# A change to a kernel

A Trainium2 kernel in raw Bass. Each change is traced through the code before it is run; then its result is given, and at the end why.

## The inputs

From the reference program:

~~~python
kernel_name = 'mk_sandwich_d2_jaxref_r8_55eb37'
~~~

The reference program's inputs, by name, type and shape:

~~~text
L0_attn_x: float32 [2, 1024, 256]
L0_attn_wq: float32 [256, 256]
L0_attn_wk: float32 [256, 64]
L0_attn_wv: float32 [256, 64]
L0_attn_wo: float32 [256, 256]
L0_ffn_W_fc: float32 [1024, 256]
L0_ffn_W_proj: float32 [256, 1024]
L1_attn_W_in: float32 [256, 1216]
L1_attn_W_out: float32 [512, 256]
L1_attn_dt_bias: float32 [64]
L1_attn_A_log: float32 [64]
L1_attn_D_param: float32 [64]
L1_attn_B_bias: float32 [64, 64]
L1_attn_C_bias: float32 [64, 64]
L1_attn_rope_freqs: float32 [64, 32]
L1_attn_norm_w: float32 [512]
L1_ffn_factors: float32 [8, 256, 256]
L1_ffn_bias: float32 [256]
~~~

## The kernel

This version passes the check below. Parts that the changes do not touch are left out, as marked.

~~~python
from contextlib import ExitStack
import numpy as np
import concourse.bass as bass
from concourse import mybir
F32 = mybir.dt.float32
BF16 = mybir.dt.bfloat16
ALU = mybir.AluOpType
ACT = mybir.ActivationFunctionType
AX = mybir.AxisListType.X
P = 128
BLOCKS = 4
ARENA = 43392
C = 256
KC = C // P
EPS_LN = 1e-5
H0, G0, D0, WIN = 16, 4, 16, 32
HPG = H0 // G0
SPLIT = 6 * D0
# ... lines 19 to 24 stand in the diff
HEADS, HD, NS = 64, 8, 64
DI = HEADS * HD
ROT = NS // 2
EPS_SS = 1e-6
Q = 64
# ... lines 30 to 36 stand in the diff
        n = i + 1
        if n <= 4:
            nh = 4 // n
# ... lines 40 to 77 left out
        self.region, self.used = region, 0
    def take(self, *shape, dt=F32, parts=P):
        n = int(np.prod(shape))
        words = n if dt == F32 else (n + 1) // 2
        flat = self.region[0:parts, self.used:self.used + words]
        self.used += words
        if dt != F32:
            flat = flat.bitcast(dt)
        assert self.used <= self.region.shape[1], self.used
        if len(shape) == 1:
            return flat
        names = "abcdef"[:len(shape)]
        return flat.rearrange(f"p ({' '.join(names)}) -> p {' '.join(names)}", **dict(zip(names, shape)))
def build(nc, x, wq, wk, wv, wo, w_fc, w_proj, w_in, w_out, dt_bias, a_log, d_param, b_bias, c_bias, freqs, norm_w,
          factors, bias, ident_d, cos_d, sin_d, masks_d, reset_d, pick_d, spread_d, steps_d, heads_d, out):
    NB, T, _ = x.shape
    NT = T // P
# ... lines 95 to 98 left out
    with ctx:
        def sb(name, shape, dt=F32):
            return ctx.enter_context(nc.sbuf_tensor(name, shape, dt))
        def sem(name):
            return ctx.enter_context(nc.semaphore(name))
        PS = ctx.enter_context(nc.psum_tensor("PS", [P, 8, 512], F32))
        def psb(bank, n=1):
            return PS[:, bank, :].bitcast(BF16)
        ident = sb("ident", [P, P])
# ... lines 108 to 115 left out
        w_in_s = sb("w_in_s", [P, KC, 2 * DI + 3 * NS])
# ... lines 117 to 120 left out
        dtb = sb("dtb", [P, HEADS])
        dpar = sb("dpar", [P, HEADS])
        rate = sb("rate", [P, 1])
# ... lines 124 to 126 left out
        X = sb("X", [P, NT, C])
        S = sb("S", [P, NT, C])
        XN = S
        XT = sb("XT", [P, KC, T])
        bst = sb("bst", [P, NT, 6])
        mv = sb("mv", [P, NT, 2])
        var = sb("var", [P, 2 * NT])
        power = sb("power", [P, 2 * NT])
        rstd = sb("rstd", [P, 2 * NT])
# ... lines 136 to 140 left out
        arena = Arena(region)
# ... lines 142 to 173 left out
        arena = Arena(region)
# ... lines 175 to 183 left out
        onesc = sbl("onesc", [P, 1])
        touch = sbl("touch", [P, 1])
        gs = sbl("gs", [P, NT])
        arena = Arena(region)
        arena.used = spare_at
# ... lines 189 to 193 left out
        arena.used = attention_used
        XF = arena.take(NT, C)
        arena.used = attention_used
        TW = arena.take(2, 2048)
# ... lines 198 to 203 left out
        ternary_used = arena.used
        setup_used = attention_used + 4096
        arena = Arena(region)
        XS = arena.take(NT, DI)
        XV = arena.take(4, T)
        XW = arena.take(NT, DI)
        ELT = arena.take(NT, HEADS)
        CD = arena.take(PAIRS, T // Q)
# ... lines 212 to 231 stand in the diff
        arena.used = shared
        T1 = arena.take(2, T)
        T2 = arena.take(2, T)
        PB1 = arena.take(2, T)
        PB2 = arena.take(T)
        PC1 = arena.take(2, T)
        PC2 = arena.take(T)
        BT = arena.take(2, NT, P)
        DD = arena.take(2, T)
# ... lines 241 to 244 left out
        arena.used = max(arena.used, setup_used, prep_used)
# ... lines 246 to 249 left out
        NL = arena.take(HEADS, Q, dt=BF16)
# ... lines 251 to 258 left out
        arena.used = small_at
# ... lines 260 to 267 left out
        arena.used = shared
# ... lines 269 to 272 left out
        sources_d = nc.dram_tensor("sources_scratch", (HEADS, 3, T), BF16, kind="Internal").ap()
        turns_d = nc.dram_tensor("turns_scratch", (PAIRS, 3, 8, P), BF16, kind="Internal").ap()
        s_w = sem("weights_loaded")
# ... lines 276 to 280 left out
        s_rt = sem("root_ready")
# ... lines 282 to 337 left out
        s_inc = sem("in_proj_copied")
        s_ab = sem("dt_abs_ready")
        s_lg = sem("dt_log_ready")
        s_bd = sem("bc_dup_ready")
        s_bdt = sem("bc_dup_transposed")
        s_xv = sem("bc_rows_ready")
        s_dt = sem("dt_ready")
        s_dtt = sem("dt_transposed")
        s_dtc = sem("dt_t_ready")
        s_ix = sem("x_projected")
        s_xc = sem("x_projection_copied")
        s_rst = sem("reset_loaded")
        s_lh = sem("decays_ready")
        s_lp = sem("parts_ready")
        s_cum = sem("sums_of_steps_ready")
        s_ln = sem("log_steps_ready")
        s_lq = sem("source_parts_ready")
        s_lqs = sem("source_parts_stored")
        s_lc = sem("chunk_decays_masked")
        s_eh = sem("decay_exps_ready")
        s_tk = sem("decays_transposed")
        s_tkc = sem("decays_by_token_ready")
# ... lines 360 to 366 left out
        s_nl = sem("decay_weights_loaded")
        s_mv0 = sem("first_rows_loaded")
        s_mv = sem("rows_loaded")
        s_prep = sem("token_factors_ready")
        s_zm = sem("phases_ready")
        s_nz = sem("negative_turn_weights_ready")
        s_t1 = sem("sines_ready")
# ... lines 374 to 403 left out
        NLOAD = 13
# ... lines 405 to 409 left out
        def rooted(b, name):
            return b * len(ROOTS) + ROOTS.index(name) + 1
        @block.sync
        def _(sp):
# ... lines 414 to 422 left out
            ):
                sp.dma_start(dst, src, allow_slow_non_contiguous=True).then_inc(s_first, 16)
# ... lines 425 to 435 left out
            ):
                sp.dma_start(dst, src, allow_slow_non_contiguous=True).then_inc(s_w, 16)
# ... lines 438 to 453 left out
            for b in range(NB):
# ... lines 455 to 475 left out
                sp.dma_start(RST, reset_d).then_inc(s_rst, 16)
                sp.wait_ge(s_lp, b + 1)
                sp.dma_start(parts_d[:, 0:3, :], LP).then_inc(s_lps, 16)
                sp.wait_ge(s_lps, (b + 1) * 16)
# ... lines 480 to 502 stand in the diff
                        if not (last and k >= 2):
                            swap(it * 4 + k + 2, k)
# ... lines 505 to 520 left out
        def _(pool):
# ... lines 522 to 525 left out
            def loop_constants():
                pool.wait_ge(s_qxt, NT)
                pool.wait_ge(s_w, 16 * NLOAD)
# ... lines 529 to 614 left out
            def root(b, name, dst, lo=0, hi=NT):
                pool.wait_ge(s_va, rooted(b, name))
                nc.gpsimd.tensor_tensor(dst[:, lo:hi], var[:, lo:hi], power[:, lo:hi], ALU.pow).then_inc(s_rt, 1)
# ... lines 618 to 627 left out
            for b in range(NB):
                root(b, "att", rstd)
                for i in range(NT):
# ... lines 631 to 638 left out
                    ):
                        src = part[:, r, H0:20, :].unsqueeze(2)
# ... lines 641 to 651 left out
                root(b, "ff_b", rstd, NT - 2, NT)
                for half in range(2):
                    for k in range(1, HK):
                        pool.wait_ge(s_hq, b * 16 + half * HK + k + 1)
                        nc.gpsimd.tensor_tensor(HQ[:, 0], HQ[:, 0], HQ[:, k], ALU.add)
                        pool.drain()
                    pool.drain().then_inc(s_hs, 1)
                for half in range(2):
                    g = slice(4 * half, 4 * half + 4)
# ... lines 661 to 675 stand in the diff
                        pool.wait_ge(s_pm, at(b, n))
                        nc.gpsimd.tensor_tensor(PB1[:, r], PB1[:, r], PB2, ALU.add).then_inc(s_bb, 1)
                slots(0)
# ... lines 679 to 681 left out
                if b + 1 < NB:
                    pool.wait_ge(s_yd, (b + 1) * PAIRS)
# ... lines 684 to 688 left out
        def _(act):
# ... lines 690 to 697 left out
            nc.scalar.mul(nident[:], ident[:], -1.0).then_inc(s_wb, 1)
            weights = [w1T.rearrange("p k h -> p (k h)"), w2T.rearrange("p k c -> p (k c)")]
            def late_constants(n):
                act.wait_ge(s_wtp, n + 1)
                src = PS[:, MAX_BANKS[n % 3], :]
                if n == 0:
                    nc.scalar.copy(rows[:], src[:, 0:4 * PAIRS].rearrange("p (k r) -> p k r", k=4)).then_inc(s_wtc, 1)
# ... lines 705 to 707 left out
                    nc.scalar.copy(heads, heads_f.rearrange("p (k c) -> p k c", k=4)).then_inc(s_kc, 1)
                    act.drain()
                    act.wait_ge(s_fz, 13 * 16)
                else:
# ... lines 712 to 714 left out
                    nc.scalar.copy(weights[u // 4][:, (u % 4) * 512:(u % 4 + 1) * 512], src).then_inc(s_wtc, 1)
# ... lines 716 to 719 left out
            for b in range(NB):
                transposed_input(b, 0)
                act.wait_ge(s_one, b + 1)
                for i in range(NT + 2):
# ... lines 724 to 732 left out
                    if 0 < i <= NT:
# ... lines 734 to 738 left out
                        nc.scalar.copy(dst, SP1[:, n % 2, 0:H0, :].unsqueeze(2).to_broadcast(list(dst.shape))).then_inc(s_qxq, 1)
# ... lines 740 to 751 left out
                for step in plan:
                    kind, i = step[:2]
                    if kind == "score":
                        act.wait_ge(s_st, b * nunits + u + 1)
                        act.wait_ge(s_pv, b * nunits + max(u - 2 * G0 + 1, 0))
                        nc.scalar.activation(PB[:, u % (2 * G0), :], PS[:, 2 + u % 2, :], ACT.Exp).then_inc(s_p, 1)
# ... lines 758 to 760 left out
                    elif kind == "local2":
                        act.wait_ge(s_slu, b * NT + i + 1)
                        nc.scalar.activation(PLE[:], PL[:], ACT.Exp).then_inc(s_ple, 1)
                    elif kind == "local3":
                        act.wait_ge(s_ol, b * NT + i + 1)
                        act.wait_ge(s_ot, b * NT + max(i - 1, 0))
                        nc.scalar.copy(OL2[:, i % 2, :], PS[:, 7, :]).then_inc(s_olc, 1)
                    elif kind == "rows":
                        act.wait_ge(s_mst, b * NT + i + 1)
                        act.wait_ge(s_mr, (b * NT + i) * 48)
                        nc.scalar.copy(MS[:], psb(7)[0:3 * H0, 0:P]).then_inc(s_ms, 1)
                    elif kind == "flush":
                        act.wait_ge(s_pv, b * nunits + sum(s[0] == "score" and s[1] <= i for s in plan))
                        act.wait_ge(s_ot, b * NT + i)
                        nc.scalar.copy(OG[:], PS[:, 4, :]).then_inc(s_og, 1)
# ... lines 776 to 778 left out
                    elif kind == "out3":
                        act.wait_ge(s_wo, b * NT + i + 1)
                        nc.scalar.copy(S[:, i, :], PS[:, 7, 0:C]).then_inc(s_s, 1)
                if b == 0:
                    nc.scalar.activation(rate[64:128], alog[64:128], ACT.Exp)
                    act.drain()
                    nc.scalar.mul(rate[64:128], rate[64:128], -1.0).then_inc(s_na, 1)
                transposed_input(b, 1, 0, 4)
                for half in range(2):
# ... lines 788 to 803 left out
                    for c in range(KC):
                        act.wait_ge(s_yf, b * 4 + half * 2 + c + 1)
                        act.wait_ge(s_y, b * 4 + half * 2)
                        nc.scalar.copy(YF[:, c], PS[:, 5 + c, :]).then_inc(s_yfc, 1)
                    act.wait_ge(s_wts, 32 * half)
                    for j in range(2):
# ... lines 810 to 847 stand in the diff
                    nc.scalar.activation(T1[:, k % 2], PS[:, 0:2, :].rearrange("p k t -> p (k t)"), ACT.Sin,
                                         scale=-6.283185).then_inc(s_t1, 1)
                def spread_decays(n, k):
                    act.wait_ge(s_ss, at(b, n, 2))
                    nc.scalar.copy(DEC[:, k % 2, :, 1:16],
                                   CD[:, bass.ds(n, 1), 0:15].to_broadcast([P, 16, 15])).then_inc(s_d0, 1)
# ... lines 854 to 858 left out
                def decays(n, k):
                    act.wait_ge(s_dp, at(b, n))
                    act.wait_ge(s_mt, at(b, n, 2))
                    nc.scalar.activation(DD[:, k % 2], PS[:, 0:2, :].rearrange("p k t -> p (k t)"),
                                         ACT.Exp).then_inc(s_de, 1)
                def out_copy(n, k):
                    act.wait_ge(s_yt, at(b, n))
                    act.wait_ge(s_yi, at(b, n, 2))
                    nc.scalar.copy(YC[:, k % 2], PS[:, 6, :]).then_inc(s_yc, 1)
# ... lines 868 to 881 left out
                def slots(it, first, last):
                    for k in range(4):
                        n = it * 4 + k
                        spread_decays(n, k)
                        if not (last and k >= 2):
                            sines(n + 2, k)
                        turn_copy(n, k, 0)
                        if not (first and k == 0):
                            out_copy(n - 1, k + 3)
                        decays(n, k)
# ... lines 892 to 899 stand in the diff
                with act.Fori(1, LAST) as it:
                    slots(it, False, False)
                slots(LAST, False, True)
                out_copy(PAIRS - 1, 1)
                for i in range(NT + 2):
# ... lines 905 to 908 left out
                    if 0 < i <= NT:
# ... lines 910 to 912 left out
                        nc.scalar.activation(GQ, XS[:, n, :], ACT.Square, accum_out=gs[:, n:n + 1]).then_inc(s_sq, 1)
                        act.wait_ge(s_gt, b * NT + n + 1)
                        act.wait_ge(s_so, b * NT + max(n - 1, 0))
                        nc.scalar.copy(GT[:, n % 2], PS[:, 2 + n % 2, :].rearrange("p (k t) -> p k t", k=4)).then_inc(s_gtc, 1)
                    if i > 1:
                        n = i - 2
                        act.wait_ge(s_so, b * NT + n + 1)
                        nc.scalar.copy(S[:, n, :], PS[:, 4 + n % 2, 0:C]).then_inc(s_s, 1)
                transposed_input(b, 3)
        @block.vector
        def _(dve):
# ... lines 924 to 932 left out
            def root():
                dve.drain().then_inc(s_va, 1)
# ... lines 935 to 945 left out
            def normalized(b, name, X=X, lo=0, hi=NT):
                dve.wait_ge(s_rt, rooted(b, name))
                for i in range(lo, hi):
                    nc.vector.tensor_scalar(XN[:, i, :], X[:, i, :], mv[:, i, 0:1], rstd[:, i:i + 1], ALU.subtract,
                                            ALU.mult).then_inc(s_xn, 1)
            def added(b, name, block, lo, hi, rms=False):
                w = slice(lo, hi)
                dve.wait_ge(s_rt, rooted(b, name))
# ... lines 954 to 967 left out
            for b in range(NB):
# ... lines 969 to 973 left out
                for i in range(NT):
# ... lines 975 to 980 left out
                    bc = lambda t, a, e: t[:, i, a:e].unsqueeze(1).to_broadcast([P, 20, e - a])
# ... lines 982 to 996 left out
                for step in plan:
                    kind, i = step[:2]
                    if kind == "max":
                        _, _, h, nh, k0, nk = step
                        dve.wait_ge(s_sm, b * npieces + p + 1)
                        src = PS[:, MAX_BANKS[p % 3], 0:nh * nk * P].rearrange("p (h k) -> p h k", h=nh)
                        nc.vector.reduce_max(MB[:, h:h + nh, k0 // 4], src, AX).then_inc(s_smu, 1)
                        p += 1
                    elif kind == "local1":
# ... lines 1006 to 1009 left out
                        nc.vector.tensor_tensor(PL[:].rearrange("p (h k) -> p h k", h=H0), sl,
                                                ML[:].unsqueeze(2).to_broadcast([P, H0, WIN]), ALU.subtract).then_inc(s_slu, 1)
# ... lines 1012 to 1015 left out
                    elif kind == "split":
# ... lines 1017 to 1029 left out
                        nc.vector.tensor_tensor(MX[:, 2, :], NR[:], MX[:, 1, :], ALU.subtract).then_inc(s_mx, 1)
                        dve.drain()
                    elif kind == "out1":
                        if b == 0 and i == NT - 1:
                            dve.wait_ge(s_w, 16 * NLOAD)
# ... lines 1035 to 1048 left out
                        nc.vector.tensor_tensor(AG2[:], AG[:], AL[:], ALU.add).then_inc(s_at, 1)
# ... lines 1050 to 1053 left out
                for u in range(2 * HK):
                    if b == 0 and u == HK:
                        dve.wait_ge(s_fac, 32)
                        nc.vector.tensor_reduce(fsum[:], fac.rearrange("p k r e -> p k e r"), AX, ALU.add).then_inc(s_fs, 1)
# ... lines 1058 to 1063 stand in the diff
                    nc.vector.tensor_scalar(var[:, lo:hi], PS[:, 4, lo:hi], 1.0 / HID, EPS_FF, ALU.mult, ALU.add)
                    root()
                    moments(S, lo, hi, b * BLOCKS * NT + NT)
                    dve.wait_ge(s_rt, rooted(b, f"ffq_{half}"))
                    scaled_variance(lo, hi)
# ... lines 1069 to 1120 stand in the diff
                    dve.wait_ge(s_bb, at(b, n, 1))
                    dve.wait_ge(s_bc, at(b, n, 1))
                    dve.wait_ge(s_yt, at(b, n, 2))
                    g = lambda j: rows[:, j, bass.ds(n, 1)]
                    nc.vector.scalar_tensor_tensor(PB1[:, k % 2], XV[:, 0], g(0), T1[:, k % 2], ALU.add, ALU.mult)
                    nc.vector.scalar_tensor_tensor(PB2, XV[:, 1], g(1), T2[:, k % 2], ALU.add, ALU.mult)
                    nc.vector.scalar_tensor_tensor(PC1[:, k % 2], XV[:, 2], g(2), T1[:, k % 2], ALU.add, ALU.mult)
                    nc.vector.scalar_tensor_tensor(PC2, XV[:, 3], g(3), T2[:, k % 2], ALU.add, ALU.mult).then_inc(s_pm, 1)
                def rotated_c(n, k):
                    dve.wait_ge(s_pm, at(b, n))
                    nc.vector.tensor_tensor(PC1[:, k % 2], PC1[:, k % 2], PC2, ALU.add).then_inc(s_bc, 1)
                def mixing(n, k):
# ... lines 1133 to 1135 left out
                    nc.vector.tensor_tensor(MT[:, k % 2].rearrange("p (k t) -> p k t", k=2), PS[:, 2:4, :],
                                            DD[:, k % 2].rearrange("p (k t) -> p k t", k=2), ALU.mult).then_inc(s_mt, 1)
                    dve.wait_ge(s_zc, at(b, n))
                    dve.wait_ge(s_d0, at(b, n))
                    nc.vector.tensor_tensor_scan(SS[:, k % 2].rearrange("p e k -> p (e k)"),
                                                 DEC[:, k % 2].rearrange("p e k -> p (e k)"),
                                                 PS[:, 5, 15:271], 0.0, ALU.mult, ALU.add).then_inc(s_ss, 1)
                def pair_outputs(n):
                    dve.wait_ge(s_yi, at(b, n + 1))
                    e = ELT[:, :, bass.ds(n * 2, 4)].unsqueeze(3).to_broadcast([P, NT, 4, HD])
                    y = PS[:, 7, :].rearrange("p (y t e d) -> p y t e d", y=2, t=NT, d=HD)
                    own = XS[:, :, bass.ds(n * 16, 32)].rearrange("p t (e d) -> p t e d", d=HD)
                    d = dpar[:, bass.ds(n * 2, 4)].unsqueeze(1).unsqueeze(3).to_broadcast([P, NT, 4, HD])
                    nc.vector.tensor_tensor(YT, y[:, 0], e, ALU.mult)
                    nc.vector.tensor_tensor(own, own, d, ALU.mult)
                    dve.drain()
                    nc.vector.tensor_tensor(YT, YT, y[:, 1], ALU.add)
                    dve.drain()
                    nc.vector.tensor_tensor(own, own, YT, ALU.add).then_inc(s_yd, 2)
# ... lines 1155 to 1162 stand in the diff
                            pair_outputs(n - 3)
                slots(0, True, False)
                with dve.Fori(1, LAST) as it:
                    slots(it, False, False)
                slots(LAST, False, True)
                mixing(PAIRS - 1, 3)
                pair_outputs(PAIRS - 2)
                def gate(i):
                    dve.wait_ge(s_sz, b * NT + i + 1)
                    nc.vector.tensor_tensor(XS[:, i, :], XS[:, i, :], SZ[:, i % 2], ALU.mult).then_inc(s_gg, 1)
# ... lines 1173 to 1176 left out
                def rank_out(lo, hi):
                    for i in range(lo, hi):
                        dve.wait_ge(s_f, b * NT + i + 1)
                        nc.vector.scalar_tensor_tensor(S[:, i, :], PS[:, i % 4, 0:C], RANK ** -0.5, bias_s[:],
                                                       ALU.mult, ALU.add).then_inc(s_s, 1)
# ... lines 1182 to 1197 left out
                dve.wait_ge(s_rt, rooted(b, "gq_0"))
# ... lines 1199 to 1206 left out
                dve.wait_ge(s_rt, rooted(b, "gq_1"))
# ... lines 1208 to 1222 left out
        def _(pe):
            mm = nc.tensor.matmul
            tr = nc.tensor.transpose
            pe.wait_ge(s_first, 16 * NFIRST)
            pe.wait_ge(s_wb, 1)
            def late_constants(n):
# ... lines 1229 to 1239 left out
                for q in range(4):
                    if u < 4:
                        k, h = u // 2, (u % 2) * 4 + q
                        src = TW[:, 0, h * C + k * P:h * C + (k + 1) * P]
                    else:
                        h, k = (u - 4) * 2 + q // 2, q % 2
                        src = TW[:, 1, k * HID + h * P:k * HID + (h + 1) * P]
                    last = tr(PS[:, MAX_BANKS[n % 3], q * P:(q + 1) * P], src, ident[:])
                last.then_inc(s_wtp, 1)
            def transpose_input(b, block, lo=0, hi=NT):
                for i in range(lo, hi):
                    if block in (1, 2) and i == 1:
                        pe.wait_ge(s_s, b * BLOCKS * NT + block * NT)
                    pe.wait_ge(s_xn, b * BLOCKS * NT + block * NT + i + 1)
                    pe.wait_ge(s_xt, b * BLOCKS * NT + block * NT + max(i - 1, 0))
                    for k in range(KC):
                        last = tr(PS[:, 6 + i % 2, k * P:(k + 1) * P], XN[:, i, k * P:(k + 1) * P], ident[:])
                    last.then_inc(s_xtp, 1)
            def transposed(b, block, hi=NT):
                pe.wait_ge(s_xt, b * BLOCKS * NT + block * NT + hi)
            for b in range(NB):
                transpose_input(b, 0)
                transposed(b, 0)
                for i in range(NT + 2):
# ... lines 1264 to 1278 left out
                    if i >= 2:
                        n = i - 2
                        pe.wait_ge(s_w, 16 * NLOAD)
# ... lines 1282 to 1300 left out
                for step in plan:
# ... lines 1302 to 1326 left out
                    elif kind == "local3":
                        pe.wait_ge(s_w, 16 * NLOAD)
# ... lines 1329 to 1340 left out
                    elif kind == "rows":
                        pe.wait_ge(s_w, 16 * NLOAD)
# ... lines 1343 to 1393 left out
                for half in range(2):
# ... lines 1395 to 1413 left out
                    if half == 1:
                        pe.wait_ge(s_va, rooted(b, "ffq_0"))
# ... lines 1416 to 1419 left out
                    for j in range(2):
                        for i in range(2):
                            for c in range(KC):
                                last = tr(PS[:, (7, 5)[j], i * C + c * P:i * C + (c + 1) * P],
                                          YF[:, c, (2 * j + i) * P:(2 * j + i + 1) * P], ident[:])
                        last.then_inc(s_y, 1)
                def project_steps(i):
                    pe.wait_ge(s_inc, b * NT + max(i - 1, 0))
                    for c in range(KC):
                        last = mm(PS[:, 2 + i % 2, 0:3 * NS], XT[:, c, i * P:(i + 1) * P], w_in_s[:, c, 2 * DI:],
                                  start=c == 0, stop=c == KC - 1)
                    last.then_inc(s_in, 1)
                def project_x(i):
# ... lines 1433 to 1461 stand in the diff
                        for q in range(4):
                            last = mm(PS[32 * q:32 * q + 32, 6 + i % 2, k * P:(k + 1) * P], v,
# ... lines 1464 to 1479 stand in the diff
                    pe.wait_ge(s_de, at(b, n, 3))
                    for half in range(2):
                        z, turns = PS[:, half, :], flat(MV[0:96, bass.ds(it, 1), half * 512:(half + 1) * 512])
                        mm(z, flat(FZ[0:96, bass.ds(n, 1), :]), turns, start=True, stop=False)
                        mm(z, whole[:, 0], ones_r, start=False, stop=False)
                        mm(z, whole[:, 1], ones_r, start=False, stop=False)
                        last = mm(z, flat(NFZ[0:96, bass.ds(n, 1), :]), turns, start=False, stop=True)
                    last.then_inc(s_zm, 1)
                def decay_args(it, k, ahead):
                    n = it * 4 + k
                    if ahead:
                        pe.wait_ge(s_t1, at(b, n + 2))
# ... lines 1492 to 1506 left out
                def gram(n, k, half):
                    r = k % 2
                    if half == 0:
                        pe.wait_ge(s_w, 16 * NLOAD)
# ... lines 1511 to 1564 left out
                def slots(it, first, last_):
                    for k in range(4):
                        n = it * 4 + k
                        if not (first and k == 0):
                            outputs(n - 1, k + 3)
                        turn(n, k, 0)
                        decay_args(it, k, not (last_ and k >= 2))
                        gram(n, k, 0)
# ... lines 1573 to 1579 stand in the diff
                        elif not last_:
                            phases(it + 1, k - 1)
                        if not (first and k == 0):
                            turn_outputs(n - 1, k + 3)
                pe.wait_ge(s_nz, 1)
                pe.wait_ge(s_fz, 13 * 16)
# ... lines 1586 to 1595 stand in the diff
                    slots(it, False, False)
                slots(LAST, False, True)
                outputs(PAIRS - 1, 3)
                turn_outputs(PAIRS - 1, 3)
                pe.wait_ge(s_yd, (b + 1) * PAIRS)
# ... lines 1601 to 1630 left out
def constants(T):
# ... lines 1632 to 1643 left out
    return dict(
        ident=np.eye(P, dtype=np.float32), cos=by_tile(cos), sin=by_tile(sin), masks=masks,
# ... lines 1646 to 1678 left out
~~~

## The check

Each version is built for the chip and then run in the instruction-level simulator with its race detector on. The run must end, and the outputs must be finite and agree with the reference within bounds. A version can fail by a data race, a semaphore race, a deadlock, NaN or inf, wrong values, a read of memory that it has not written, or a refusal by the build. The simulator fills memory that was never written with NaN and refuses most reads of bytes that still belong to an earlier tile.

## Change 1, to the kernel above

~~~diff
--- before.py
+++ after.py
@@ -19,6 +19,7 @@
 NEG = -1e30
 QX_BANKS = ((0, 1, 2), (3, 6, 7))
 MAX_BANKS = (0, 1, 5)
+X_BANKS = (0, 1, 2, 3, 2, 3, 2, 3)
 EPS_FF = float(np.finfo(np.float32).eps)
 HID, GROUP = 1024, 64
 HK = HID // P
@@ -30,7 +31,7 @@
 PAIRS = HEADS // 2
 ROUND = 1.5 * 2.0 ** 23
 RANK = 8
-ROOTS = ("att", "att_a", "ff_a", "att_b", "ff_b", "ffq_0", "ffo_0", "ss_0", "ffq_1", "ffo_1", "ss_1", "bc",
+ROOTS = ("att", "att_a", "ff_a", "att_b", "ff_b", "ffq_0", "ffo_0", "ss_0", "ffq_1", "ffo_1", "ss_1", "bc_0", "bc_1",
          "gq_0", "go_0", "rk_0", "gq_1", "go_1", "rk_1", "out_0", "out_1")
 def attention_plan(NT):
     def pieces(i):
@@ -212,20 +213,22 @@
         MV = arena.take(PAIRS // 4, T, dt=BF16)
         shared = arena.used
         BCD = arena.take(NT, 3 * NS)
-        BSQ = arena.take(NT, 2 * NS)
+        DT = arena.take(NT, 2, HEADS)
         DTA = arena.take(NT, HEADS)
         DTE = arena.take(NT, HEADS)
-        WT = DTA
+        arena.used = shared + 4 * T
+        BSQ = arena.take(NT, 2 * NS)
         BN = arena.take(NT, 2 * NS)
-        DT = arena.take(NT, 2, HEADS)
         CUM = arena.take(T)
         LH = arena.take(T)
         LRES = BSQ.rearrange("p t n -> p (t n)")
         LP = arena.take(3, T, dt=BF16)
+        arena.used = shared + 10 * T
         ELH = arena.take(T)
         WH = arena.take(T)
-        LCH = DTE.rearrange("p t h -> p (t h)").rearrange("p (r k) -> p r k", r=PAIRS)
         LQ = arena.take(3, T, dt=BF16)
+        LCH = arena.take(PAIRS, T // Q)
+        WT = arena.take(NT, HEADS)
         RST = LQ.rearrange("p q t -> p (q t)").bitcast(F32)[:, 0:T]
         LN, LS = WH, CUM
         prep_used = arena.used
@@ -480,23 +483,24 @@
                 sp.wait_ge(s_fz, 13 * 16)
                 cum = parts_d[0:HEADS].rearrange("(i q) a t -> (q a) i t", q=8)
                 low = parts_d[HEADS:].rearrange("(i q) a t -> (q a) i t", q=8)
-                for lo, hi, done in ((0, 1, s_mv0), (1, PAIRS // 4, s_mv)):
+                def load_rows(lo, hi, done):
                     for q in range(3):
                         sp.dma_start(MV[32 * q:32 * q + 32, lo:hi], cum[:, lo:hi]).then_inc(done, 16)
                     sp.dma_start(MV[96:128, lo:hi], low[:, lo:hi]).then_inc(done, 16)
-                sp.wait_ge(s_lq, b + 1)
-                sp.dma_start(sources_d, LQ[64:128]).then_inc(s_lqs, 16)
-                sp.wait_ge(s_lqs, (b + 1) * 16)
-                for a in range(3):
-                    sp.dma_start(NL[64 + 16 * a:80 + 16 * a], sources_d[:, a].rearrange("h (k s) -> k h s", s=Q)
-                                 ).then_inc(s_nl, 16)
                 def swap(n, k):
                     sp.wait_ge(s_t1, at(b, n))
                     for q in range(4):
                         sp.dma_start(T2[32 * q:32 * q + 32, k % 2, :],
                                      T1[32 * (q ^ 1):32 * (q ^ 1) + 32, k % 2, :]).then_inc(s_t2[k % 2], 16)
-                sp.wait_ge(s_prep, b + 1)
+                load_rows(0, 1, s_mv0)
+                sp.wait_ge(s_lq, b + 1)
+                sp.dma_start(sources_d, LQ[64:128]).then_inc(s_lqs, 16)
                 swap(0, 0)
+                sp.wait_ge(s_lqs, (b + 1) * 16)
+                for a in range(3):
+                    sp.dma_start(NL[64 + 16 * a:80 + 16 * a], sources_d[:, a].rearrange("h (k s) -> k h s", s=Q)
+                                 ).then_inc(s_nl, 16)
+                load_rows(1, PAIRS // 4, s_mv)
                 swap(1, 1)
                 def slots(it, last):
                     for k in range(4):
@@ -661,15 +665,8 @@
                     root(b, f"ffq_{half}", rstd, g.start, g.stop)
                     root(b, f"ffo_{half}", coef, g.start, g.stop)
                     root(b, f"ss_{half}", rstd, g.start, g.stop)
-                root(b, "bc", rstd, 0, 2 * NT)
-                pool.wait_ge(s_lp, b + 1)
-                nc.gpsimd.tensor_tensor(LQ[64:128, 0], LS[64:128], onesc[64:128].to_broadcast([HEADS, T]), ALU.mult)
-                pool.drain()
-                nc.gpsimd.tensor_tensor(LS[64:128], LS[64:128], LQ[64:128, 0], ALU.subtract)
-                pool.drain()
-                nc.gpsimd.tensor_copy(LQ[64:128, 1], LS[64:128])
-                pool.drain()
-                nc.gpsimd.tensor_tensor(LQ[64:128, 2], LS[64:128], LQ[64:128, 1], ALU.subtract).then_inc(s_lq, 1)
+                for g in range(2):
+                    root(b, f"bc_{g}", rstd, NT * g, NT * g + NT)
                 def slots(it):
                     for k in range(4):
                         n, r = it * 4 + k, k % 2
@@ -810,38 +807,47 @@
                         act.wait_ge(s_y, b * 4 + half * 2 + j + 1)
                         i = half * 4 + 2 * j
                         nc.scalar.copy(S[:, i:i + 2, :].rearrange("p t c -> p (t c)"), PS[:, (7, 5)[j], :]).then_inc(s_s, 2)
+                def copy_x(i):
+                    act.wait_ge(s_ix, b * NT + i + 1)
+                    nc.scalar.copy(XS[:, i, :], PS[:, X_BANKS[i], :]).then_inc(s_xc, 1)
+                def copy_bc(i):
+                    act.wait_ge(s_bdt, b * NT + i + 1)
+                    nc.scalar.copy(XV[:, :, i * P:(i + 1) * P],
+                                   PS[:, 6 + i % 2, :].rearrange("p (k t) -> p k t", k=4)).then_inc(s_xv, 1)
                 for g in range(2):
+                    w = slice(4 * g, 4 * g + 4)
                     transposed_input(b, 2, 4 * g, 4 * g + 4)
                     for i in range(4 * g, 4 * g + 4):
                         act.wait_ge(s_in, b * NT + i + 1)
                         nc.scalar.copy(BCD[:, i, :], PS[:, 2 + i % 2, 0:3 * NS]).then_inc(s_inc, 1)
-                def copy_x(i):
-                    act.wait_ge(s_ix, b * NT + i + 1)
-                    nc.scalar.copy(XS[:, i, :], PS[:, i % 4, :]).then_inc(s_xc, 1)
-                act.wait_ge(s_ab, b + 1)
-                nc.scalar.activation(DTE, DTA, ACT.Abs)
-                act.drain()
-                nc.scalar.activation(DTE, DTE, ACT.Exp, scale=-1.0)
+                    act.wait_ge(s_ab, 2 * b + g + 1)
+                    nc.scalar.activation(DTE[:, w], DTA[:, w], ACT.Abs)
+                    act.drain()
+                    nc.scalar.activation(DTE[:, w], DTE[:, w], ACT.Exp, scale=-1.0)
+                    if g == 0:
+                        for i in range(2):
+                            copy_x(i)
                 act.drain()
                 nc.scalar.activation(DTE, DTE, ACT.Ln, bias=1.0).then_inc(s_lg, 1)
-                for i in range(3):
+                for i in (2, 3):
                     copy_x(i)
-                act.wait_ge(s_cum, b + 1)
+                act.wait_ge(s_dtt, b + 1)
                 nc.scalar.activation(LN[64:128], PS[64:128, 4:6, :].rearrange("p k t -> p (k t)"), ACT.Ln,
                                      scale=float(NS) ** -0.5).then_inc(s_ln, 1)
-                for i in range(3, NT):
+                for i in (4, 5):
                     copy_x(i)
+                for i in range(4):
+                    copy_bc(i)
+                act.wait_ge(s_cum, b + 1)
+                nc.scalar.activation(ELH[64:128], LH[64:128], ACT.Exp)
+                for i in range(4, NT - 1):
+                    copy_bc(i)
                 act.wait_ge(s_lh, b + 1)
-                nc.scalar.activation(ELH[64:128], LH[64:128], ACT.Exp)
                 nc.scalar.activation(WH[64:128], WH[64:128], ACT.Exp).then_inc(s_eh, 1)
-                for i in range(NT):
-                    act.wait_ge(s_bdt, b * NT + i + 1)
-                    nc.scalar.copy(XV[:, :, i * P:(i + 1) * P],
-                                   PS[:, 6 + i % 2, :].rearrange("p (k t) -> p k t", k=4)).then_inc(s_xv, 1)
                 act.wait_ge(s_tk, b + 1)
-                nc.scalar.copy(ELT, PS[:, 1, :].rearrange("p (t h) -> p t h", t=NT))
-                nc.scalar.activation(CD, PS[:, 3, :].rearrange("p (r k) -> p r k", r=PAIRS), ACT.Exp)
-                nc.scalar.copy(WT, PS[:, 2, :].rearrange("p (t h) -> p t h", t=NT)).then_inc(s_tkc, 1)
+                nc.scalar.copy(ELT, PS[:, 4, :].rearrange("p (t h) -> p t h", t=NT))
+                nc.scalar.copy(WT, PS[:, 2, :].rearrange("p (t h) -> p t h", t=NT))
+                nc.scalar.activation(CD, PS[:, 3, :].rearrange("p (r k) -> p r k", r=PAIRS), ACT.Exp).then_inc(s_tkc, 1)
                 def sines(n, k):
                     act.wait_ge(s_zm, at(b, n))
                     act.wait_ge(s_pm, at(b, n, 2))
@@ -892,8 +898,11 @@
                         turn_copy(n, k, 1)
                         if k % 2 == 1 and not (last and k == 3):
                             inputs(n + 1, k + 1)
-                for k in range(2):
-                    sines(k, k)
+                sines(0, 0)
+                copy_bc(NT - 1)
+                for i in (6, 7):
+                    copy_x(i)
+                sines(1, 1)
                 act.wait_ge(s_prep, b + 1)
                 inputs(0, 0)
                 slots(0, True, False)
@@ -1058,6 +1067,33 @@
                     dve.wait_ge(s_rl, b * 16 + u + 1)
                     nc.vector.tensor_tensor(hT[:, u % HK, (u // HK) * 512:(u // HK + 1) * 512], RL[:, u % 2],
                                             RL[:, u % 2], ALU.mult).then_inc(s_hh, 1)
+                def step_inputs(g):
+                    w = slice(4 * g, 4 * g + 4)
+                    dve.wait_ge(s_inc, b * NT + 4 * g + 4)
+                    nc.vector.tensor_tensor(DTA[:, w], BCD[:, w, 2 * NS:], dtb[:].unsqueeze(1).to_broadcast([P, 4, HEADS]),
+                                            ALU.add).then_inc(s_ab, 1)
+                def squares(g):
+                    w = slice(4 * g, 4 * g + 4)
+                    nc.vector.tensor_tensor(BSQ[:, w], BCD[:, w, 0:2 * NS], BCD[:, w, 0:2 * NS], ALU.mult)
+                def bc_mean_square(g):
+                    w, v = slice(4 * g, 4 * g + 4), slice(NT * g, NT * g + NT)
+                    dve.drain()
+                    nc.vector.tensor_reduce(var[:, v], BSQ[:, w].rearrange("p t (w n) -> p (t w) n", w=2), AX, ALU.add)
+                    dve.drain()
+                    nc.vector.tensor_scalar(var[:, v], var[:, v], 1.0 / NS, EPS_SS, ALU.mult, ALU.add)
+                    root()
+                def bc_normalized(g):
+                    w, v = slice(4 * g, 4 * g + 4), slice(NT * g, NT * g + NT)
+                    dve.wait_ge(s_rt, rooted(b, f"bc_{g}"))
+                    nc.vector.tensor_tensor(BN[:, w].rearrange("p t (w n) -> p t w n", w=2),
+                                            BCD[:, w, 0:2 * NS].rearrange("p t (w n) -> p t w n", w=2),
+                                            rstd[:, v].rearrange("p (t w) -> p t w", w=2).unsqueeze(3).to_broadcast([P, 4, 2, NS]),
+                                            ALU.mult).then_inc(s_bd, 1)
+                def steps_twice(g):
+                    w = slice(4 * g, 4 * g + 4)
+                    for c in range(2):
+                        last = nc.vector.scalar_tensor_tensor(DT[:, w, c], DTA[:, w], 1e-30, DTE[:, w], ALU.max, ALU.add)
+                    last.then_inc(s_dt, 1)
                 for half in range(2):
                     lo, hi = 4 * half, 4 * half + 4
                     dve.wait_ge(s_qs, b * 2 + half + 1)
@@ -1069,52 +1105,57 @@
                     added(b, f"ffo_{half}", 1, lo, hi, rms=True)
                     moments(X, lo, hi)
                     variance(lo, hi)
+                    if half == 1:
+                        step_inputs(0)
+                        squares(0)
                     normalized(b, f"ss_{half}", X, lo, hi)
-                dve.wait_ge(s_inc, (b + 1) * NT)
-                nc.vector.tensor_tensor(DTA, BCD[:, :, 2 * NS:], dtb[:].unsqueeze(1).to_broadcast([P, NT, HEADS]),
-                                        ALU.add).then_inc(s_ab, 1)
-                nc.vector.tensor_tensor(BSQ, BCD[:, :, 0:2 * NS], BCD[:, :, 0:2 * NS], ALU.mult)
-                dve.drain()
-                nc.vector.tensor_reduce(var[:, 0:2 * NT], BSQ.rearrange("p t (w n) -> p (t w) n", w=2), AX, ALU.add)
-                dve.drain()
-                nc.vector.tensor_scalar(var[:, 0:2 * NT], var[:, 0:2 * NT], 1.0 / NS, EPS_SS, ALU.mult, ALU.add)
+                bc_mean_square(0)
+                step_inputs(1)
+                squares(1)
+                bc_mean_square(1)
+                bc_normalized(0)
                 dve.wait_ge(s_lg, b + 1)
-                nc.vector.scalar_tensor_tensor(DT[:, :, 0], DTA, 1e-30, DTE, ALU.max, ALU.add)
-                nc.vector.scalar_tensor_tensor(DT[:, :, 1], DTA, 1e-30, DTE, ALU.max, ALU.add).then_inc(s_dt, 1)
-                root()
-                dve.wait_ge(s_rt, rooted(b, "bc"))
+                steps_twice(0)
+                steps_twice(1)
+                bc_normalized(1)
                 dve.wait_ge(s_dtt, b + 1)
                 dve.wait_ge(s_rst, (b + 1) * 16)
-                nc.vector.tensor_tensor_scan(CUM, RST, PS[:, 4:6, :].rearrange("p k t -> p (k t)"), 0.0, ALU.mult, ALU.add).then_inc(s_cum, 1)
+                nc.vector.tensor_tensor_scan(CUM, RST, PS[:, 4:6, :].rearrange("p k t -> p (k t)"), 0.0, ALU.mult, ALU.add)
                 dve.drain()
-                nc.vector.tensor_scalar(LH, CUM, rate[:], None, ALU.mult)
+                nc.vector.tensor_scalar(LH, CUM, rate[:], None, ALU.mult).then_inc(s_cum, 1)
                 dve.drain()
+                nc.vector.tensor_copy(LP[:, 0], LH)
+                dve.drain()
+                nc.vector.tensor_tensor(LRES, LH, LP[:, 0], ALU.subtract)
+                dve.drain()
+                nc.vector.tensor_copy(LP[:, 1], LRES)
+                dve.drain()
+                nc.vector.tensor_tensor(LP[:, 2], LRES, LP[:, 1], ALU.subtract).then_inc(s_lp, 1)
                 lh, ls = (a[64:128].rearrange("h (k s) -> h k s", s=Q) for a in (LH, LS))
                 dve.wait_ge(s_ln, b + 1)
                 nc.vector.tensor_tensor(LS[64:128], LH[64:128], LN[64:128], ALU.subtract)
                 dve.drain()
                 nc.vector.tensor_tensor(WH[64:128].rearrange("h (k s) -> h k s", s=Q),
                                         lh[:, :, Q - 1:Q].to_broadcast([HEADS, T // Q, Q]), ls, ALU.subtract).then_inc(s_lh, 1)
-                nc.vector.tensor_copy(LP[:, 0], LH)
-                nc.vector.memset(PS[:, 5, :], 0.0)
-                dve.drain()
-                nc.vector.tensor_tensor(LRES, LH, LP[:, 0], ALU.subtract)
                 nc.vector.tensor_tensor(LCH[64:128], lh[:, :, Q - 1].unsqueeze(1).to_broadcast([HEADS, PAIRS, T // Q]),
                                         spread[64:128, 0:PAIRS].unsqueeze(2).to_broadcast([HEADS, PAIRS, T // Q]),
                                         ALU.mult).then_inc(s_lc, 1)
+                nc.vector.tensor_copy(LQ[64:128, 0], LS[64:128])
                 dve.drain()
-                nc.vector.tensor_copy(LP[:, 1], LRES)
+                nc.vector.tensor_tensor(LS[64:128], LS[64:128], LQ[64:128, 0], ALU.subtract)
                 dve.drain()
-                nc.vector.tensor_tensor(LP[:, 2], LRES, LP[:, 1], ALU.subtract).then_inc(s_lp, 1)
+                nc.vector.tensor_copy(LQ[64:128, 1], LS[64:128])
                 dve.drain()
-                nc.vector.tensor_tensor(BN.rearrange("p t (w n) -> p t w n", w=2),
-                                        BCD[:, :, 0:2 * NS].rearrange("p t (w n) -> p t w n", w=2),
-                                        rstd[:].rearrange("p (t w) -> p t w", w=2).unsqueeze(3).to_broadcast([P, NT, 2, NS]),
-                                        ALU.mult).then_inc(s_bd, 1)
+                nc.vector.tensor_tensor(LQ[64:128, 2], LS[64:128], LQ[64:128, 1], ALU.subtract).then_inc(s_lq, 1)
+                nc.vector.memset(PS[:, 5, :], 0.0)
+                def weighted(lo, hi):
+                    dve.wait_ge(s_xc, b * NT + hi)
+                    return nc.vector.tensor_tensor(XW[:, lo:hi].rearrange("p t (h d) -> p (t h) d", d=HD),
+                                                   XS[:, lo:hi].rearrange("p t (h d) -> p (t h) d", d=HD),
+                                                   WT[:, lo:hi].rearrange("p t h -> p (t h)").unsqueeze(2).to_broadcast(
+                                                       [P, (hi - lo) * HEADS, HD]), ALU.mult)
                 dve.wait_ge(s_tkc, b + 1)
-                nc.vector.tensor_tensor(XW.rearrange("p t (h d) -> p (t h) d", d=HD), XS.rearrange("p t (h d) -> p (t h) d", d=HD),
-                                        WT.rearrange("p t h -> p (t h)").unsqueeze(2).to_broadcast([P, NT * HEADS, HD]),
-                                        ALU.mult).then_inc(s_prep, 1)
+                weighted(0, 6)
                 def products(n, k):
                     dve.wait_ge(s_t2[k % 2], b * PAIRS * 32 + (n - k % 2) * 32 + 64)
                     dve.wait_ge(s_g, at(b, n, 2))
@@ -1155,8 +1196,12 @@
                 def slots(it, first, last):
                     for k in range(4):
                         n = it * 4 + k
+                        if first and k == 0:
+                            dve.wait_ge(s_xv, (b + 1) * NT)
                         products(n, k)
-                        if not (first and k == 0):
+                        if first and k == 0:
+                            weighted(6, NT).then_inc(s_prep, 1)
+                        else:
                             mixing(n - 1, k + 3)
                         rotated_c(n, k)
                         if k % 2 == 1 and not (first and k == 1):
@@ -1433,29 +1478,13 @@
                     if i == 2:
                         pe.wait_ge(s_inc, (b + 1) * NT)
                     if i > 3:
-                        pe.wait_ge(s_xc, b * NT + i - 3)
+                        pe.wait_ge(s_xc, b * NT + i - 1)
                     for c in range(KC):
-                        last = mm(PS[:, i % 4, :], XT[:, c, i * P:(i + 1) * P], w_in_s[:, c, DI:2 * DI], start=c == 0,
+                        last = mm(PS[:, X_BANKS[i], :], XT[:, c, i * P:(i + 1) * P], w_in_s[:, c, DI:2 * DI], start=c == 0,
                                   stop=c == KC - 1)
                     last.then_inc(s_ix, 1)
-                for g in range(2):
-                    transpose_input(b, 2, 4 * g, 4 * g + 4)
-                    transposed(b, 2, 4 * g + 4)
-                    for i in range(4 * g, 4 * g + 4):
-                        project_steps(i)
-                    for i in ((0, 1), (2,))[g]:
-                        project_x(i)
-                pe.wait_ge(s_w, 16 * NLOAD)
-                pe.wait_ge(s_dt, b + 1)
-                for i in range(NT):
-                    last = tr(PS[:, 4 + i // 4, (i % 4) * P:(i % 4 + 1) * P],
-                              DT[:, i].rearrange("p c h -> p (c h)"), ident[:])
-                last.then_inc(s_dtt, 1)
-                for i in range(3, NT):
-                    project_x(i)
-                pe.wait_ge(s_xc, (b + 1) * NT)
-                pe.wait_ge(s_bd, b + 1)
-                for i in range(NT):
+                def expand(i):
+                    pe.wait_ge(s_bd, 2 * b + i // 4 + 1)
                     pe.wait_ge(s_xv, b * NT + max(i - 1, 0))
                     for k in range(4):
                         v = BN[:, i].rearrange("p (w i two) -> p w two i", w=2, two=2)[:, k // 2, k % 2]
@@ -1464,16 +1493,32 @@
                                       nident[:] if k % 2 == 1 and q % 2 == 0 else ident[:],
                                       start=True, stop=True, tile_position=(0, 32 * q))
                     last.then_inc(s_bdt, 1)
+                for g in range(2):
+                    transpose_input(b, 2, 4 * g, 4 * g + 4)
+                    transposed(b, 2, 4 * g + 4)
+                    for i in range(4 * g, 4 * g + 4):
+                        project_steps(i)
+                    for i in range(2 * g, 2 * g + 2):
+                        project_x(i)
                 pe.wait_ge(s_w, 16 * NLOAD)
+                for i in range(NT):
+                    if i % 4 == 0:
+                        pe.wait_ge(s_dt, 2 * b + i // 4 + 1)
+                    last = tr(PS[:, 4 + i // 4, (i % 4) * P:(i % 4 + 1) * P],
+                              DT[:, i].rearrange("p c h -> p (c h)"), ident[:])
+                last.then_inc(s_dtt, 1)
+                for i in (4, 5):
+                    project_x(i)
+                for i in range(NT - 1):
+                    expand(i)
                 pe.wait_ge(s_eh, b + 1)
-                for k, src in ((1, ELH), (2, WH)):
+                pe.wait_ge(s_xc, b * NT + 6)
+                for k, src in ((4, ELH), (2, WH)):
                     for i in range(NT):
                         tr(PS[:, k, i * HEADS:(i + 1) * HEADS], src[64:128, i * P:(i + 1) * P], ident[64:128, 64:128])
                 pe.wait_ge(s_lc, b + 1)
                 mm(PS[:, 3, :], spread[64:128, PAIRS:], LCH[64:128].rearrange("h r k -> h (r k)"),
                    start=True, stop=True).then_inc(s_tk, 1)
-                pe.wait_ge(s_tkc, b + 1)
-                pe.wait_ge(s_xv, (b + 1) * NT)
                 flat = lambda a: a.rearrange("r o c -> r (o c)")
                 def phases(it, k):
                     n = it * 4 + k
@@ -1573,7 +1618,7 @@
                         turn(n, k, 1)
                         gram(n, k, 1)
                         chunk_sums(n, k)
-                        if first and k == 0:
+                        if first and k == 1:
                             pe.wait_ge(s_mv, (b + 1) * 4 * 16)
                         if k == 0:
                             phases(it, 3)
@@ -1586,10 +1631,16 @@
                 pe.wait_ge(s_fzz, 2)
                 pe.wait_ge(s_kc, 1)
                 pe.wait_ge(s_mv0, (b + 1) * 4 * 16)
-                for k in range(3):
-                    if k:
-                        pe.wait_ge(s_t1, b * PAIRS + k)
+                phases(0, 0)
+                expand(NT - 1)
+                for i in (6, 7):
+                    if i == 6:
+                        pe.wait_ge(s_tkc, b + 1)
+                    project_x(i)
+                for k in (1, 2):
+                    pe.wait_ge(s_t1, b * PAIRS + k)
                     phases(0, k)
+                pe.wait_ge(s_xv, (b + 1) * NT)
                 pe.wait_ge(s_nl, (b + 1) * 3 * 16)
                 slots(0, True, False)
                 with pe.Fori(1, LAST) as it:
~~~

### Trace

1. Hunks in order.
- `X_BANKS`: projection tile i goes to banks 0,1,2,3,2,3,2,3.
- `ROOTS`: "bc" becomes "bc_0", "bc_1".
- Arena: `DT` moves up; `BSQ`, `BN`, `CUM`, `LH`, `LP` start at shared+4T; `ELH`, `WH`, `LQ` and separate `LCH`, `WT` start at shared+10T.
- SP: `swap(0, 0)` comes earlier, `s_prep` wait removed, later `MV` rows delayed.
- Pool: two roots; the `LQ` block and its `s_lp` wait leave.
- ACT: halves for `DTE`; Ln of PS 4:6 waits `s_dtt`, not `s_cum`; `ELT` from bank 4; `copy_bc(7)`, `copy_x(6,7)` after `sines(0, 0)`.
- DVE: work in halves, `s_cum` moves to `LH`, `LQ` block, `memset` of bank 5 later, `weighted` split.
- PE: `expand`, bank 4 for `ELH`, `phases(0, 0)` earlier, `s_mv` wait at k == 1.

2. Sizes. `slice(4*half, ...)` over two halves gives NT = 8, T = 1024. Words from `shared`: BCD 0–1536, DT 1536–2560, DTA 2560–3072, DTE 3072–3584; BSQ/LRES 4T–5T, BN 5T–6T, CUM/LS 6T–7T, LH 7T–8T, LP 8T–9.5T; ELH 10T–11T, WH/LN 11T–12T, LQ/RST 12T–13.5T, LCH 512, WT 512, end 14.5T. The loop view: T1 0–2T, T2 2T–4T, PB1 4T–6T, PB2 6T–7T, PC1 7T–9T, PC2 9T–10T, BT 10T–12T, DD 12T–14T; the takes after `DD` are left out, so no total is formed.

3. Counts. `s_ab`, `s_dt`, `s_bd` rise twice per b; waits `2*b+g+1`, `2*b+i//4+1` match. `s_xc`, `s_ix`, `s_xv`, `s_bdt` rise eight times, in index order on each engine. DVE calls `root()` once per `bc_mean_square`, matching the two names, and Pool roots columns 0:8 then 8:16.

4. Is there a cycle? DVE in half 1 waits `s_inc` ≥ 4; that needs `s_xn` for tiles 0–3 of block 2 (given in half 0), and PE reaches `project_steps(0..3)` after its half-1 transposes, which need nothing later from DVE in the printed lines. ACT waits `s_ab` 1, copies x 0,1 (projected in g = 0), then needs `normalized("ss_1")`, which follows `squares(0)` freely. Later: PE `expand(6)` needs `s_xv` ≥ 5, given by `copy_bc(4)` after `s_cum`, which needs only `s_dtt` and `s_rst`. `project_x(6)` waits `s_tkc`, raised before `sines(0, 0)`. `project_x(7)` waits `s_xc` ≥ 6, already met. DVE `products(0,0)` waits `s_xv` 8 and `s_t2`; SP reaches `swap(0, 0)` after `s_lq`. The chain runs through.

5. `var` and `rstd` columns. `bc_mean_square(0)` writes `var[:, 0:8]`; Pool's "ss_1" root read `var[:, 4:8]`, and `normalized` waited for that root. Pool's "bc_0" writes `rstd[:, 0:8]` after `root()`, a `dve.drain()` behind `normalized`'s reads of `rstd[:, 4:8]`. Both are ordered.

6. Banks 4:6, two readers. Before, the scan `tensor_tensor_scan(CUM, RST, PS[:, 4:6, :]...)` carried `.then_inc(s_cum, 1)` and ACT did `act.wait_ge(s_cum, b + 1)` ahead of `activation(LN[64:128], PS[64:128, 4:6, :]..., ACT.Ln)`. Now ACT waits `s_dtt`, the same increment that releases the scan. Does another line separate them? For b = 0: ACT before the Ln waits `s_ix` 3, 4 and `s_dtt` 1. `s_dtt` follows DVE's `steps_twice`, which stands before the scan. DVE before the scan waits `s_rt` ("bc_1"), `s_dtt` 1, `s_rst` 16; its `s_ln` wait comes only after the `LP` parts. ACT's `s_cum` wait now sits after the Ln and four `copy_bc`. No edge joins the two in either direction. The scan reads all 128 partitions, the Ln partitions 64–127: banks 4 and 5, quadrants 2 and 3 are shared. The Trainium skill, page "PSUM — Partial Sum Buffer", states that two engines on one bank and quadrant at once raise `PSUM_COLLISION`, ScalarE read against VectorE read included, and that colliding readers mostly get wrong data. The pair is unordered on every schedule, for each b.

7. Bank 4 rewritten by the `ELH` transposes. PE waits `s_eh` 1, raised by ACT after `s_cum` (scan done, drain, `LH`) and after `s_lh`, which DVE raises behind `s_ln`. Both readers of step 6 are finished by then. `ELT` is copied after `s_tk`.

8. Bank 5 `memset`. DVE waited `s_ln` earlier and drained after the scan, so both readers are done. `chunk_sums` is left out; PE enters `slots` only after `s_nl`, which follows `s_lq`, but that increment sits on the instruction before the `memset`. The waits ahead of it in `slots` decide this: `decay_args` waits `s_t1` for `sines(2, 0)`, which stands behind ACT's `s_prep` wait, and DVE raises `s_prep` after the `memset`.

9. Banks 2, 3. `project_x(4)` waits `s_xc` 3 (copy of tile 2), `project_x(5)` waits 4. `WH` transposes into bank 2 and the `LCH` matmul into bank 3 follow `s_xc` ≥ 6. `project_x(6)` and (7) follow `s_tkc`, now on the last of ACT's three reads; ScalarE's queue is strict FIFO. The first `gram` follows `s_t1` 2 from `sines(1, 1)`, issued behind `copy_x(6,7)`.

10. Banks 0, 1. `phases(0, 0)` writes them after `s_xc` ≥ 6 covers copies 0 and 1. In g = 0, `project_x(0,1)` is unchanged. Banks 6, 7: `expand(7)` waits `s_xv` ≥ 6, the copy of tile 5; the first expands follow `transposed(b, 2, 8)`.

11. Overlaps with the loop view. `sines(0,0)` writes T1[:,0] (0–1024, inside BCD); BCD's last reader `bc_normalized(1)` raises `s_bd` 2, waited in `expand(4)` before `phases(0,0)`. `swap(0,0)` writes 2T–3T (DT, DTA), read before `s_dtt` and `s_dt`. `products(0,0)` writes 4T–5T, 6T–8T and 9T–10T: `LP` (8T–9.5T) was stored with `s_lps` waited on SP before `swap`; `LS`, `LH` are DVE's own, behind `s_t2`. PB1[:,1] covers BN and follows `s_xv` 8. DD covers `LQ`, stored before `s_nl`; DD[:,1] also reaches LCH, read before `s_tk`. `WT` at 14T–14.5T is last read by `weighted(6, NT)`, which raises `s_prep`, waited by ACT before `inputs`; its alias is left out.

12. `LQ` written over `RST`: the scan read `RST` several drains earlier. `LS` over `CUM`: `LH` was formed and drained. `tensor_copy(LQ0, LS)` has a drain after the `LS` write; both its SBUF operands start at partition 64. The in-place subtract on `LS` follows a drain behind the `WH` op.

13. `s_mv`. `phases(0, 3)` at k = 0 uses `MV[:, 0]`, covered by `s_mv0`; `phases(1, 0)` first comes at k = 1, behind the moved wait for 64.

14. Weighing. Counts, layout and bank reuse close, with step 11 resting partly on omitted lines. Step 6 does not close: the removed `s_cum` wait was the sole order between two engines' reads of banks 4 and 5. It is met first in b = 0 and exists on every schedule. The forecast is a PSUM bank conflict between the DVE scan and the ACT Ln; the doubt is whether the detector counts a read against a read.

Verdict before the run: it fails with a data race (chance of passing: 27 in 100).

### Result

The version failed with a data race.

~~~text
PsumBankConflict: PSUM bank conflict (core 0): DVE READ(PS) and the earlier Activation READ(PS) both use PSUM bank 4, partitions 64-95, and nothing orders them: the earlier instruction is Activation instruction #357 and engine DVE is only synchronized with Activation instructions through #354.
Prior Instruction I-1948 : ACT Activation wait:S[dt_transposed]>=1 out=[dt.float32@region_set+2805760:[[43392, 64], [1, 1024]]] in=[dt.float32@PS_set+264192:[[4096, 64], [1, 1024]], 0, 0.125, 0] func=ActivationFunctionType.Ln  update:S[log_steps_ready]++1
Current Instruction I-4850 : DVE TensorScalarPtr wait:S[reset_loaded]>=16 out=[dt.float32@region_set+23552:[[43392, 128], [1, 1024]]] in=[dt.float32@region_set+29696:[[43392, 128], [1, 1024]], 0, dt.float32@PS_set+2048:[[4096, 128], [1, 1024]]] op0=AluOpType.mult reverse0=False op1=AluOpType.add reverse1=False apply_transpose=False is_tensor_scalar_addr=False is_scalar_tensor_tensor=True is_tensor_tensor_scan=True negate_second_output=False 
~~~

## Trying a fix

Step 6 found this fault. The message pairs its two reads on bank 4, partitions 64-95: Activation #357, the Ln released by `dt_transposed`, and the DVE scan, synchronized only through #354. A repair must order the pair; moving the `s_ln` wait before the scan keeps the early Ln.

~~~diff
--- before.py
+++ after.py
@@ -1121,4 +1121,5 @@
                 dve.wait_ge(s_dtt, b + 1)
                 dve.wait_ge(s_rst, (b + 1) * 16)
+                dve.wait_ge(s_ln, b + 1)
                 nc.vector.tensor_tensor_scan(CUM, RST, PS[:, 4:6, :].rearrange("p k t -> p (k t)"), 0.0, ALU.mult, ALU.add)
                 dve.drain()
@@ -1133,5 +1134,4 @@
                 nc.vector.tensor_tensor(LP[:, 2], LRES, LP[:, 1], ALU.subtract).then_inc(s_lp, 1)
                 lh, ls = (a[64:128].rearrange("h (k s) -> h k s", s=Q) for a in (LH, LS))
-                dve.wait_ge(s_ln, b + 1)
                 nc.vector.tensor_tensor(LS[64:128], LH[64:128], LN[64:128], ALU.subtract)
                 dve.drain()
~~~

The increment sits on the Ln itself, so the scan starts after both banks have been read. Ln needs `s_lg`, x tiles 2 and 3 and `s_dtt`, none of which waits for the scan, so no cycle forms. Counts and space stay the same, and the `LS` subtraction is still behind `s_ln`. A hidden fault remains possible: an alias in left-out lines. Passing is more likely than not. Chance of passing: 73 in 100.

The patched version passed the check.

The run confirms that the moved `s_ln` wait orders the two reads and that the outputs agree; the patched version was not run on a chip. The patch cures the fault and gives up the overlap of the scan with the Ln. `act.wait_ge(s_cum, b + 1)` before the Ln was another place for the order.

## Why change 1 failed

The Trainium skill, page "PSUM — Partial Sum Buffer", gives the rule: two engines may not use one bank and quadrant at once, read against read included. A chip is harmed whenever the reads overlap: `PSUM_COLLISION` and mostly wrong data. Before the change, the increment of `s_cum` sat on the scan itself, and ScalarE's wait for it held the Ln until the scan had completed.

The trace in hindsight. Step 6 decided it, naming the pair, the banks and the lost `s_cum` order.

Step 4 is false in one phrase: `s_cum` "needs only `s_dtt` and `s_rst`". The scan also follows the `s_rt` wait for "bc_1" in `bc_normalized(1)`, as step 6 lists; the no-cycle finding stands.

Step 11 is false in one phrase as well: `LH` is not DVE's own, because ScalarE reads it in `activation(ELH[64:128], LH[64:128], ACT.Exp)`. The overwrite by `products(0,0)` is still ordered, since DVE waits `s_tkc` first and ScalarE raises that after the `ELH` exponential.

The message settles the doubt of step 14: the detector counts a read against a read. Step 11 (what aliases `WT`) rested on left-out lines. The patched version keeps it unchanged, so the simulator accepts it; on a chip, not run.

To carry over. When an increment moves to a later instruction or a wait is swapped for an earlier semaphore, list every PSUM bank and quadrant that two engines both use, by reads or writes, and find the line that still orders them; a shared wait on the producer does not order two readers.
